# A change to a kernel

A Trainium2 kernel in raw Bass for eight cores. Each change is traced through the code before it is run; then its result is given, and at the end why.

## The inputs

From the reference program:

~~~python
kernel_name = 'mk_sandwich_d1_jaxref_1024_da26eb'
def setup_inputs(seed: int = 0):
    np.random.seed(seed)
    _w = jnp.asarray
    def _L0_attn_setup():
        import jax, jax.numpy as jnp
        import numpy as np
        import math
        EMB = 1024
        HEADS = 16
        W_STD = 0.02
        key = jax.random.key(seed)
        kx, kk, kq, kv, ku = jax.random.split(key, 5)
        b, t, e = (2, 2048, EMB)
        x = jax.random.normal(kx, (b, t, e), dtype=jnp.float32)
        Wk = jax.random.normal(kk, (e, e), dtype=jnp.float32) * W_STD
        Wq = jax.random.normal(kq, (e, e), dtype=jnp.float32) * W_STD
        lim = 1.0 / math.sqrt(e)
        Wv = jax.random.uniform(kv, (e, e), dtype=jnp.float32, minval=-lim, maxval=lim)
        Wu = jax.random.uniform(ku, (e, e), dtype=jnp.float32, minval=-lim, maxval=lim)
        bu = jnp.zeros((e,), dtype=jnp.float32)
        return {'x': x, 'Wk': Wk, 'Wq': Wq, 'Wv': Wv, 'Wu': Wu, 'bu': bu}
    _L0_attn_in = _L0_attn_setup()
    def _L0_ffn_setup():
        import jax, jax.numpy as jnp
        import numpy as np
        R = 64
        key = jax.random.key(seed)
        k1, k2, k3 = jax.random.split(key, 3)
        B, S, D_IN, D_OUT = (8, 4096, 1024, 1024)
        x = jax.random.normal(k1, (B, S, D_IN), dtype=jnp.float32)
        weight = jax.random.normal(k2, (D_OUT, D_IN), dtype=jnp.float32) * (1.0 / np.sqrt(D_IN))
        disha = jax.random.normal(k3, (R, D_OUT), dtype=jnp.float32) * 0.01
        return {'x': x, 'weight': weight, 'disha': disha}
    _L0_ffn_in = _L0_ffn_setup()
    _d = {
        "L0_attn_x": _L0_attn_in["x"],
        "L0_attn_Wk": _L0_attn_in["Wk"],
        "L0_attn_Wq": _L0_attn_in["Wq"],
        "L0_attn_Wv": _L0_attn_in["Wv"],
        "L0_attn_Wu": _L0_attn_in["Wu"],
        "L0_attn_bu": _L0_attn_in["bu"],
        "L0_ffn_weight": _L0_ffn_in["weight"],
        "L0_ffn_disha": _L0_ffn_in["disha"],
    }
    _x0 = _d["L0_attn_x"]
    _d["L0_attn_x"] = jax.random.normal(jax.random.fold_in(jax.random.key(seed), 1), (16, 2048, 1024), dtype=_x0.dtype)
    del _x0
    return _d
~~~

## The kernel

This version passes the check below. Parts that the changes do not touch are left out, as marked.

~~~python
import contextlib
import numpy as np
import ml_dtypes
import concourse.bass as bass
import concourse.mybir as mybir
from concourse.bass_utils import run_bass_kernel_spmd
F32 = mybir.dt.float32
BF16 = mybir.dt.bfloat16
AF = mybir.ActivationFunctionType
ALU = mybir.AluOpType
NB = 2
T = 2048
D = 1024
NTC = 16
NDC = 8
NFC = 8
NW = 4
NUN = NB * NW * NFC
NST = 16
NG = NUN * NST
NGL = NG - NFC * NST
NIT = NB * NTC
QR = 10
EPS = 1e-5
SCALE = 0.125
class Chain:
    def __init__(self, eng, sem):
        self.eng, self.sem, self.n = eng, sem, 0
    def tick(self, inst):
        inst.then_inc(self.sem, 1)
        self.n += 1
    def wait(self):
        self.eng.wait_ge(self.sem, self.n)
class Timetable:
    def __init__(self):
        self.order = []
        self.at = {}
        self.fill = [[] for _ in range(NG)]
        self.head = [[] for _ in range(4)]
# ... lines 40 to 43 left out
        for n in range(NG // 8 - 1):
            if n % 2 or 8 * n >= NGL:
                self.due.append((8 * n + 10, [("A", n)]))
        for tc in range(NTC):
            self.due.append((self.ln_step(tc) + 12, [("L", tc, 0), ("L", tc, 1)]))
        self.due.sort()
        for c in range(4):
            self.head[c] = [("K", 0, 0, c)]
            if c < 2:
                self.head[c] += [("Q", 0, c, 0)]
            self.head[c] += [("V", 0, 0, 2 * c), ("V", 0, 0, 2 * c + 1)]
            for g in self.head[c]:
                self.enter(g)
        for b in range(NB):
            for w in range(NW):
                self.window(b, w)
        n0 = NIT - 2
        self.tail = [("A", NG // 8 - 1), ("Y", n0, 0), ("Y", n0, 1), ("Y", n0 + 1, 0),
                     ("Y", n0 + 1, 1)]
        for g in self.tail:
            self.enter(g)
        self.services()
    def enter(self, g):
        self.at[g] = len(self.order)
        self.order.append(g)
    @staticmethod
    def step(s):
        if s < NGL:
            u, st = divmod(s, NST)
            return u, st // 8, st % 8
        sub, k = divmod(s - NGL, NST * NFC // 2)
        return NUN - NFC + k // 8, sub, k % 8
    @staticmethod
    def parts(g):
        if g[0] == "gap":
            return g[1]
        if g[0] == "K":
            return NDC - g[2]
        if g[0] == "Q":
            return g[3] + 1
        if g[0] == "A":
            return 2 if 8 * g[1] >= NGL else 4
        if g[0] in ("X", "L"):
            return 4
        return 16 if g[0] == "V" else 8
    @staticmethod
    def weight(g):
        return {"V": 0.5, "X": 0.28, "L": 0.28, "A": 0.28}.get(g[0], 1.0)
    def lay(self, groups, s0, s1):
        def attempt(rate):
            t, ends, due, out = float(s0), list(self.ends), list(self.due), []
            todo = list(groups)
            while todo or (due and due[0][0] < s1):
                if due and due[0][0] <= t:
                    now = due.pop(0)[1]
                elif todo:
                    now = [todo.pop(0)]
                else:
                    t = max(t, due[0][0])
                    continue
                for g in now:
                    if g[0] == "gap":
                        t += g[1]
                        continue
                    t = max(t, ends[-2] + 2)
                    n = self.parts(g)
                    took = max(n * self.weight(g) / rate, 1.0)
                    run = {}
                    for i in range(n):
                        run.setdefault(int(t + i * took / n), []).append(i)
                    out.append((g, run))
                    t += took
                    ends = [ends[-1], max(run)]
            return t, ends, due, out
        lo, hi = 0.5, 40.0
        for _ in range(30):
            mid = (lo + hi) / 2
            if attempt(mid)[0] > s1:
                lo = mid
            else:
                hi = mid
        _, self.ends, self.due, out = attempt(hi)
        for g, run in out:
            self.enter(g)
            for s, i in run.items():
                self.fill[s].append((g, i[0], i[-1] + 1))
            self.done[g] = max(run)
    @staticmethod
    def ln_step(tc):
        return NFC * NST * (1 + tc // 7) + 4 + 18 * (tc % 7)
    def window(self, b, w):
        wi = b * NW + w
        s0 = wi * NFC * NST
        y = [[("Y", (wi - 1) * 4 + t, h) for h in range(2)] for t in range(4)]
        x = [[("X", (wi - 1) * 4 + t, h) for h in range(2)] for t in range(4)]
        f = [[("F", (wi - 1) * 4 + t, h) for h in range(2)] for t in range(4)]
        if w == 0:
            late = [y[0], y[1] + x[0], f[0], y[2] + x[1], f[1], y[3] + x[2], f[2] + x[3],
                    [("gap", 2)] + f[3]]
            for fc in range(NFC):
                g = [("Q", b, 1, 0)] if b and fc == 0 else []
                if fc < 7:
                    g += [("K", b, fc + 1, q) for q in range(4)]
                    g += [("Q", b, 0, fc + 1), ("Q", b, 1, fc + 1)]
                p = fc // 2 + 1
                if p < 4:
                    g += [("V", b, p, 4 * (fc % 2) + i) for i in range(4)]
                if wi:
                    g += late[fc]
                lead = 5 if wi == 0 and fc == 0 else 0
                self.lay(g, s0 + fc * NST + lead, s0 + (fc + 1) * NST - 1)
        elif w < 3:
            q = [("Q", b, w + 1, fc) for fc in range(NFC)]
            self.due += [(s0 + 16 * fc - 15, [q[fc]]) for fc in range(2, NFC)]
            self.due.sort()
            self.lay([q[0], q[1]], s0, s0 + 14)
            gap = ("gap", 2)
            self.lay([*y[0], *y[1], gap, *x[0], gap, *f[0], *y[2], *x[1], gap, *f[1], *y[3], *x[2],
                      gap, *f[2], *x[3], gap, *f[3]], s0 + 15, s0 + 127)
        elif b + 1 < NB:
            gap = ("gap", 2)
            self.lay([], s0, s0 + 14)
            self.lay([*y[0], *y[1], *x[0], gap, *f[0], *y[2], *x[1], gap, *f[1], *y[3], *x[2], gap,
                      *f[2]], s0 + 15, s0 + 94)
            self.lay([*x[3]] + [("K", b + 1, 0, i) for i in range(4)] + [*f[3], ("Q", b + 1, 0, 0)]
                     + [("V", b + 1, 0, i) for i in range(8)], s0 + 94, s0 + 126)
        else:
            gap = ("gap", 2)
            n = NIT - 4
            self.lay([], s0, s0 + 14)
            yl, xl, fl = [[[(k, n + i, h) for h in range(2)] for i in range(2)] for k in "YXF"]
            self.lay([*y[0], *y[1], gap, *x[0], gap, *f[0], *y[2], *x[1], gap, *f[1], *y[3]],
                     s0 + 15, s0 + 73)
            self.lay([*x[2], gap, *f[2], *yl[0], *x[3], gap, *f[3], *yl[1], *xl[0], gap,
                      *fl[0], ("gap", 4), *xl[1], gap, *fl[1]], s0 + 74, s0 + 126)
    def services(self):
        self.dve = [[] for _ in range(NG + len(self.tail) + 1)]
# ... lines 181 to 187 left out
        def put(s, it):
            self.sp[s].append(it)
        def drain(s, upto=None, most=1):
            while chain and (most > 0 or upto in chain):
# ... lines 192 to 194 left out
                if it[0] in ("Lb", "Yb", "Ye", "Fb"):
                    self.pool[s].append(("rs", it[0], it[1]))
                if it[0] == "Fd":
                    put(min(s + 1, max(s, NG)), ("out", it[1]))
                    if it[1] + 2 < NIT:
                        put(min(s + 5, max(s, NG)), ("xo", it[1] + 2))
                elif it[0] == "Lc":
                    if it[1] + 1 < NTC:
                        put(s + 1, ("xl", it[1] + 1))
        def after(g, s):
            if g[0] == "V":
                self.dve[s].append(("ev", g))
                if g[3] == 7 and (g[2] + 2 < 4 or g[1] + 1 < NB):
                    nb, np_ = (g[1], g[2] + 2) if g[2] + 2 < 4 else (g[1] + 1, g[2] - 2)
                    self.pool[s].append(("wv", nb, np_))
            elif g[0] == "K":
                self.dve[s].append(("ev", g))
                if g[3] == 3:
                    nb, nf = (g[1], g[2] + 2) if g[2] + 2 < 8 else (g[1] + 1, g[2] - 6)
                    if nb < NB:
                        self.pool[s].append(("wk", nb, nf))
                        mask.append((s + 6, ("mk", nb, nf)))
            elif g[0] == "Q":
                self.dve[s].append(("ev", g))
                if g[2]:
                    i = self.wq_order.index((g[1], 0 if g[2] == 1 else g[2], g[3])) + 2
                    if i < len(self.wq_order):
                        self.pool[s].append(("wq", i))
                        mask.append((s + 6, ("mq", i)))
            elif g[0] == "Y":
                drain(s, ("Yc", g[1] - 1), 0)
                self.dve[s].append(("ev", g))
                chain.extend([("Ya", g[1])] if g[2] == 0 else
                             [(i, g[1]) for i in ("Yb", "Yc", "Yd", "Ye", "Yf")])
                if g[2] == 1:
                    if (g[1] + 2) // 4 == g[1] // 4 and g[1] + 2 < NIT - 2:
                        put(s + 1 if s < NG else s, ("ao", g[1] + 2))
            elif g[0] == "A":
                self.dve[s].append(("ev", g))
                u, sub, _ = self.step(8 * g[1])
                if not (8 * g[1] >= NGL and sub):
                    put(s + 1 if s < NG else s, ("ob", g[1]))
                if u % NFC == NFC - 1 and not (8 * g[1] >= NGL and sub):
                    n = u // NFC * 4 + (2 * sub if 8 * g[1] >= NGL else 0)
                    put(s + 3 if s < NG else s, ("ao", n))
                    put(s + 3 if s < NG else s, ("ao", n + 1))
            elif g[0] == "X":
                self.dve[s].append(("ev", g))
            elif g[0] == "L":
                self.dve[s].append(("ev", g))
                if g[2] == 1:
                    put(s + 1, ("ls", g[1]))
            else:
                drain(s, ("Fd", g[1] - 1), 0)
                self.dve[s].append(("ev", g))
                chain.extend([("Fa", g[1])] if g[2] == 0 else
                             [("Fb", g[1]), ("Fc", g[1]), ("Fd", g[1])])
        mask = [(0, ("mk", 0, 1)), (0, ("mq", 1)), (7, ("mk", 0, 2)), (7, ("mq", 2))]
        room = 0.0
        self.pool[0] = [("wk", 0, 2), ("wq", 2), ("wv", 0, 2)]
        for s in range(NG):
            u, st = divmod(s, NST)
            wi, fc = divmod(u, NFC)
            k = s - wi * NFC * NST
            if st % 8 == 7:
                self.dve[s].append(("norm", s // 8))
            if 8 <= s < 72 and s % 4 == 0:
                self.pool[s].append(("wu" if s < 40 else "wf", (s - 8) // 4 % 8))
            if wi == 0 and fc == 7 and st < 8:
                chain.append(("weff", st))
            if wi == 1 and k == 0:
                self.sp[s].append(("xo", 0))
                self.sp[s].append(("xo", 1))
# ... lines 268 to 292 left out
        self.rs_at = {}
        for items in self.pool:
            for it in items:
                if it[0] == "rs":
                    self.rs_at[(it[1], it[2])] = len(self.rs_at)
def build_nc():
    tt = Timetable()
    nc = bass.Bass("TRN2", target_bir_lowering=False)
    x_d = nc.dram_tensor("x", [NB, T, D], F32, kind="ExternalInput").ap()
    w_d = {k: nc.dram_tensor(k, [D, D], F32, kind="ExternalInput").ap()
           for k in ("wk", "wq", "wu", "wf")}
    w_d["wv"] = nc.dram_tensor("wv", [512, 2048], F32, kind="ExternalInput").ap()
    bu_d = nc.dram_tensor("bu", [1, D], F32, kind="ExternalInput").ap()
    disha_d = nc.dram_tensor("disha", [64, D], F32, kind="ExternalInput").ap()
    mku_d = nc.dram_tensor("mku", [128, 128], BF16, kind="ExternalInput").ap()
    mkl_d = nc.dram_tensor("mkl", [128, 128], BF16, kind="ExternalInput").ap()
    ln_d = nc.dram_tensor("ln_b", [T, D], BF16).ap()
    o_d = nc.dram_tensor("o_b", [2, D, 512], BF16).ap()
    out_d = nc.dram_tensor("out", [NB, T, D], F32, kind="ExternalOutput").ap()
    es = contextlib.ExitStack()
    def sb(name, shape, dt):
        return es.enter_context(nc.sbuf_tensor(name, shape, dt))
    def pst(name, n):
        return es.enter_context(nc.psum_tensor(name, [128, n], F32))
    def sem(name):
        return es.enter_context(nc.semaphore(name))
    kfm = sb("kfm", [128, NFC * T], BF16)
    vp = sb("vp", [128, NTC * 16 * 65], BF16)
    lnxt = sb("lnxt", [128, NDC * T], BF16)
    qf = sb("qf", [128, QR * 512], BF16)
    wut = sb("wut", [128, NDC * D], BF16)
    wft = sb("wft", [128, NDC * D], BF16)
    wkb = [sb(f"wkb{j}", [128, D], BF16) for j in range(2)]
    wqb = [sb(f"wqb{j}", [128, D], BF16) for j in range(2)]
    wvb = [sb(f"wvb{j}", [128, NDC * 256], BF16) for j in range(2)]
    pt = [sb(f"pt{j}", [128, 1024], BF16) for j in range(4)]
    ob = [sb(f"ob{j}", [128, 512], BF16) for j in range(2)]
    aot = [sb(f"aot{j}", [128, D], BF16) for j in range(2)]
    xt = [sb(f"xt{j}", [128, D], F32) for j in range(3)]
    yt = sb("yt", [128, D], F32)
    xt.append(yt)
    obt = [sb(f"obt{j}", [128, 512], BF16) for j in range(2)]
    lnt = sb("lnt", [128, D], BF16)
    ft = sb("ft", [128, D], F32)
    lnb = [sb(f"lnb{j}", [128, D], BF16) for j in range(3)]
    lnx2 = sb("lnx2", [128, D], BF16)
    bub = sb("bub", [128, D], F32)
    mku = sb("mku_s", [128, 128], BF16)
    mkl = sb("mkl_s", [128, 128], BF16)
# ... lines 342 to 344 left out
    def fam(pfx):
        t = sb(pfx, [128, 2 * 18], F32)
        return [dict(st=t[:, 18 * j:18 * j + 12], mv=t[:, 18 * j + 12:18 * j + 14],
                     mean=t[:, 18 * j + 12:18 * j + 13], var=t[:, 18 * j + 13:18 * j + 14],
                     rstd=t[:, 18 * j + 14:18 * j + 15], nb=t[:, 18 * j + 15:18 * j + 16],
                     ve=t[:, 18 * j + 16:18 * j + 17], nm=t[:, 18 * j + 17:18 * j + 18])
                for j in range(2)]
    fam1, famy, famx, famf = fam("fa"), fam("fy"), fam("fx"), fam("ff")
    psS = [pst("psS0", 1024), pst("psS1", 1024)]
    psO = [pst("psO0", 512), pst("psO1", 512)]
    psF = [pst("psF0", 512), pst("psF1", 512)]
    lnp = [lnb[0], lnb[1], lnb[2], lnx2]
    d2 = aot[0]
    ld_mask, ld_bu, ld_disha = sem("ld_mask"), sem("ld_bu"), sem("ld_disha")
    ld_wk = [sem(f"ld_wk{j}") for j in range(2)]
    ld_wq = [sem(f"ld_wq{j}") for j in range(2)]
    ld_wv = [sem(f"ld_wv{j}") for j in range(2)]
    ld_wu, ld_wf = sem("ld_wu"), sem("ld_wf")
    m_wk, m_wq, d2_rdy, weff = sem("m_wk"), sem("m_wq"), sem("d2_rdy"), sem("weff")
    ld_x = [sem(f"ld_x{j}") for j in range(4)]
    ln1_st, ln1a, ln1b = sem("ln1_st"), sem("ln1a"), sem("ln1b")
    idn_v, tr_mm, tr_ev = sem("idn_v"), sem("tr_mm"), sem("tr_ev")
    st_ln = sem("st_ln")
    ln_ld1 = sem("ln_ld1")
    ones_v = sem("ones_v")
    s_mm, p_exp, av_mm, nrm = sem("s_mm"), sem("p_exp"), sem("av_mm"), sem("nrm")
    f_mm, f_ev = sem("f_mm"), sem("f_ev")
    st_ob = [sem(f"st_ob{j}") for j in range(2)]
    ld_ao = [sem(f"ld_ao{j}") for j in range(2)]
    t_x, t_xe, t_f = sem("t_x"), sem("t_xe"), sem("t_f")
    ln2_b, o_rdy = sem("ln2_b"), sem("o_rdy")
# ... lines 376 to 380 left out
    def sync_program(e):
        def lnx_dst(tc):
            return lnxt[:].rearrange("p (dc t) -> p dc t", dc=NDC)[:, :, tc * 128:(tc + 1) * 128]
# ... lines 384 to 395 left out
        for s in range(NG + len(tt.tail) + 1):
            for it in tt.sp[s]:
                if it[0] == "ao":
# ... lines 399 to 402 left out
                    if n >= 2:
                        e.wait_ge(f_mm, tt.at[("Y", n - 2, 1)] + 1)
                    done = 64 * (wi + 1) if wi < NB * NW - 1 else 64 * (wi + 1 + t // 2)
                    e.wait_ge(st_ob[0], done)
# ... lines 407 to 410 left out
                elif it[0] == "ob":
# ... lines 412 to 415 left out
                    q0, nq = (2 * sub, 2) if 8 * n >= NGL else (0, 4)
                    e.wait_ge(f_ev, tt.at[("A", n)] + 1)
                    if fc == 0 and wi >= 2:
                        e.wait_ge(f_mm, tt.at[("Y", (wi - 2) * 4 + 3, 1)] + 1)
                    e.dma_start(o_d[wi % 2, fc * 128:(fc + 1) * 128, q0 * 128:(q0 + nq) * 128],
                                obt[k % 2][:, 0:nq * 128]).then_inc(st_ob[k % 2], 16)
# ... lines 422 to 426 left out
                elif it[0] == "ls":
                    tc = it[1]
                    e.wait_ge(f_ev, tt.at[("L", tc, 1)] + 1)
                    e.dma_start(ln_d[tc * 128:(tc + 1) * 128, :], lnt[:]).then_inc(st_ln, 16)
                elif it[0] == "xo":
                    n = it[1]
                    if n < 2:
                        e.wait_ge(ln1a, NTC)
                    else:
                        e.wait_ge(st_out[n % 2], 16 * (n // 2))
                    e.dma_start(xt[n % 2][:], x_d[n // NTC, (n % NTC) * 128:(n % NTC + 1) * 128, :]
                                ).then_inc(ld_x[n % 2], 16)
                elif it[0] == "xl":
                    tc = it[1]
                    if tc == 0:
                        e.wait_ge(ln1a, NTC)
                    else:
                        e.wait_ge(ln1b, tc)
                    e.dma_start(xt[2][:], x_d[1, tc * 128:(tc + 1) * 128, :]).then_inc(ld_x[2], 16)
                else:
                    tc = it[1]
                    e.wait_ge(st_ln, 16 * (tc + 1))
                    if tc == 0:
                        e.wait_ge(f_mm, tt.at[("Q", 0, 3, 7)] + 1)
                    e.dma_start(lnx_dst(tc), ln_d[tc * 128:(tc + 1) * 128, :]
                                .rearrange("p (dc t) -> p dc t", dc=NDC)).then_inc(ln_ld1, 16)
        for j in range(2):
            e.wait_ge(st_out[j], 16 * NIT // 2)
    def pe_program(e):
        def s_step(s):
# ... lines 457 to 459 left out
            if u == 0 and sub == 0:
                e.wait_ge(f_ev, max(tt.at[("Q", 0, 0, 0)], tt.at[("K", 0, 0, (2 * j + 1) // 4)]) + 1)
            elif sub == 0 and j == 0:
                e.wait_ge(f_ev, max(tt.at[("Q", b, w, fc)], tt.at[("K", b, fc, 3)]) + 1)
            if s >= 2:
                e.wait_ge(p_exp, s - 1)
# ... lines 466 to 475 left out
        def av_step(s):
            u, sub, j = tt.step(s)
            b, w, fc = u // 32, (u // 8) % 4, u % 8
            n = s // 8
            ps, p = psO[n % 2], pt[s % 4]
            if s == 0:
                e.wait_ge(ones_v, 1)
            if j == 0 and n >= 2:
                e.wait_ge(nrm, n - 1)
            if u == 0 and sub == 0:
                e.wait_ge(f_ev, tt.at[("V", 0, 0, j)] + 1)
            elif sub == 0 and j == 0 and w == 0 and fc % 2 == 0:
                e.wait_ge(f_ev, tt.at[("V", b, fc // 2, 7)] + 1)
            e.wait_ge(p_exp, s + 1)
            for i in range(2):
                kc = 2 * j + i
                for h in range(2):
                    for qb in range(2):
                        v0 = (kc * 16 + fc * 2 + h) * 65
                        c0 = (h * 2 + qb) * 66
                        m = e.matmul(ps[:, c0:c0 + 65],
                                     p[:, h * 512 + i * 256 + qb * 128:
                                       h * 512 + i * 256 + (qb + 1) * 128],
                                     vp[:, v0:v0 + 65],
                                     start=(kc == 0 and h == 0 and qb == 0), stop=(kc == NTC - 1),
                                     skip_group_check=True)
            m.then_inc(av_mm, 1)
        def ln_wait(b, c):
            if b == 0:
                e.wait_ge(tr_ev, 8 * (c + 1))
            else:
                e.wait_ge(ln_ld1, 64 * (c + 1))
        def group(g, lo, hi):
            gi = tt.at[g]
            ps = psF[gi % 2]
            if lo == 0 and gi >= 2:
                e.wait_ge(f_ev, gi - 1)
            if g[0] == "K":
                _, b, fc, q = g
                if lo == 0:
                    e.wait_ge(m_wk, b * NFC + fc + 1)
                    if fc == 0:
                        ln_wait(b, q)
                for i in range(lo, hi):
                    dc = fc + i
# ... lines 521 to 523 left out
            elif g[0] == "Q":
                _, b, w, fc = g
                qi = tt.wq_order.index((b, 0 if w == 1 else w, fc))
                if lo == 0:
                    e.wait_ge(m_wq, qi + 1)
                    if fc == 0 and w < 2:
                        ln_wait(b, w)
                for i in range(lo, hi):
                    m = e.matmul(ps[:, :], wqb[qi % 2][:, i * 128:(i + 1) * 128],
                                 lnxt[:, i * T + w * 512:i * T + (w + 1) * 512],
                                 start=(i == 0), stop=(i == fc))
            elif g[0] == "V":
                _, b, p, tp = g
                if lo == 0:
                    e.wait_ge(ld_wv[p % 2], 16 * (b * 2 + p // 2 + 1))
                    if p == 0:
                        ln_wait(b, tp // 2)
                for i in range(lo, hi):
                    k, dc = divmod(i, NDC)
                    t0 = dc * T + (2 * tp + k) * 128
                    m = e.matmul(ps[:, k * 256:(k + 1) * 256], lnxt[:, t0:t0 + 128],
                                 wvb[p % 2][:, dc * 256:(dc + 1) * 256],
                                 start=(i == 0), stop=(dc == NDC - 1), skip_group_check=True)
            elif g[0] == "A":
                n = g[1]
                u, sub, _ = tt.step(8 * n)
                q0 = 2 * sub if 8 * n >= NGL else 0
                e.wait_ge(nrm, n + 1)
                for i in range(lo, hi):
                    m = e.matmul(ps[:, i * 128:(i + 1) * 128],
                                 ob[u % 2][:, (q0 + i) * 128:(q0 + i + 1) * 128], idn[:],
                                 start=(i == 0), stop=True, skip_group_check=True)
            elif g[0] in ("X", "L"):
                _, n, half = g
                src = lnb[2] if g[0] == "X" else lnb[n % 2]
                if lo == 0:
                    e.wait_ge(ln2_b if g[0] == "X" else ln1b, n + 1)
                for i in range(lo, hi):
                    dc = 4 * half + i
                    m = e.matmul(ps[:, i * 128:(i + 1) * 128], src[:, dc * 128:(dc + 1) * 128],
                                 idn[:], start=(i == 0), stop=True, skip_group_check=True)
            elif g[0] == "Y":
                _, n, half = g
                src, q0 = aot[n % 2], 0
                if n >= NIT - 2:
                    src, q0 = wvb[0], (n % 2) * D
                    if lo == 0:
                        e.wait_ge(f_ev, tt.at[("A", NG // 8 - 1)] + 1)
                elif lo == 0:
                    e.wait_ge(ld_ao[n % 2], 16 * (n // 2 + 1))
                    e.wait_ge(ld_wu, 128)
                for i in range(lo, hi):
                    m = e.matmul(ps[:, :], src[:, q0 + i * 128:q0 + (i + 1) * 128],
                                 wut[:, i * D + half * 512:i * D + (half + 1) * 512],
                                 start=(i == 0), stop=(i == NDC - 1))
            else:
                _, n, half = g
                if lo == 0:
                    e.wait_ge(f_ev, tt.at[("X", n, 1)] + 1)
                    e.wait_ge(weff, 8)
                for i in range(lo, hi):
# ... lines 585 to 587 left out
            if hi == tt.parts(g):
                m.then_inc(f_mm, 1)
        def turn(tc):
            for h in range(2):
# ... lines 592 to 606 left out
        for i, g in enumerate(first):
# ... lines 608 to 610 left out
            if i in (4, 8):
                s_step(i // 2 - 2)
                s_step(i // 2 - 1)
        e.wait_ge(tr_ev, 2 * NTC)
        def paired(s):
            return s // (NFC * NST) % NW == 0
# ... lines 617 to 651 left out
    def act_program(e):
        def normalise(tc):
            e.wait_ge(ln1_st, tc + 1)
            if tc >= 4:
                e.wait_ge(tr_mm, 2 * (tc - 3))
            f = fam1[tc % 2]
            e.activation(lnp[tc % 4][:], xt[tc % 4][:], AF.Identity, bias=f["nb"],
                         scale=f["rstd"]).then_inc(ln1a, 1)
        def turned(tc):
            for h in range(2):
                e.wait_ge(tr_mm, 2 * tc + h + 1)
                dst = lnxt[:].rearrange("p (dc t) -> p dc t", dc=NDC)
                e.activation(dst[:, 4 * h:4 * h + 4, tc * 128:(tc + 1) * 128],
                             psO[h][:, :].rearrange("p (dc t) -> p dc t", dc=4), AF.Copy
                             ).then_inc(tr_ev, 1)
        def exp(s):
            e.wait_ge(s_mm, s + 1)
            if s >= 4:
                e.wait_ge(av_mm, s - 3)
            e.activation(pt[s % 4][:, :], psS[s % 2][:, :], AF.Exp, scale=SCALE
                         ).then_inc(p_exp, 1)
# ... lines 673 to 687 left out
    def dve_program(e):
        own = Chain(e, dve_own)
        def stats(f, src):
            e.bn_stats(f["st"][:, 0:6], src[:, 0:512])
            own.tick(e.bn_stats(f["st"][:, 6:12], src[:, 512:1024]))
        def moments(f):
            own.wait()
            own.tick(e.bn_aggr(f["mv"], f["st"]))
            own.wait()
            e.tensor_scalar(f["ve"], f["var"], EPS, None, ALU.add).then_inc(v_rdy, 1)
        def evict(g):
            gi = tt.at[g]
            ps = psF[gi % 2]
            e.wait_ge(f_mm, gi + 1)
            if g[0] == "K":
                _, b, fc, q = g
                if b:
                    e.wait_ge(s_mm, ((b * NW - 1) * NFC + fc + 1) * NST)
                op = e.tensor_copy(kfm[:, fc * T + q * 512:fc * T + (q + 1) * 512], ps[:, :])
            elif g[0] == "Q":
                _, b, w, fc = g
                u = (b * NW + w) * NFC + fc
                if u >= QR:
                    e.wait_ge(s_mm, (u - QR + 1) * NST)
                op = e.tensor_copy(qf[:, (u % QR) * 512:(u % QR + 1) * 512], ps[:, :])
            elif g[0] == "V":
                _, b, p, tp = g
                if b:
                    e.wait_ge(av_mm, ((b * NW - 1) * NFC + 2 * p + 2) * NST)
                op = e.tensor_copy(
                    vp[:].rearrange("p (tc g c) -> p tc g c", tc=NTC, g=16)
                    [:, 2 * tp:2 * tp + 2, 4 * p:4 * p + 4, 0:64],
                    ps[:, :].rearrange("p (tc g c) -> p tc g c", tc=2, g=4))
            elif g[0] == "A":
                k = a_order.index(g[1])
                w = 128 * tt.parts(g)
                u, sub, _ = tt.step(8 * g[1])
                if 8 * g[1] >= NGL and sub:
                    fc = u % NFC
                    op = e.tensor_copy(wvb[0][:].rearrange("p (t c) -> p t c", t=2)
                                       [:, :, fc * 128:(fc + 1) * 128],
                                       ps[:, 0:w].rearrange("p (t c) -> p t c", t=2))
                else:
                    if k >= 2:
                        e.wait_ge(st_ob[k % 2], 16 * (k // 2))
                    op = e.tensor_copy(obt[k % 2][:, 0:w], ps[:, 0:w])
            elif g[0] == "X":
                _, n, h = g
                if n and h == 0:
                    e.wait_ge(f_mm, tt.at[("F", n - 1, 1)] + 1)
                elif n == 0 and h == 0:
                    e.wait_ge(tr_mm, 2 * NTC)
                op = e.tensor_copy(lnx2[:, h * 512:(h + 1) * 512], ps[:, :])
            elif g[0] == "L":
# ... lines 742 to 745 left out
            elif g[0] == "Y":
# ... lines 747 to 749 left out
                elif h == 0:
                    e.wait_ge(ln1a, NTC)
                op = e.tensor_tensor(yt[:, h * 512:(h + 1) * 512], ps[:, :],
                                     bub[:, h * 512:(h + 1) * 512], ALU.add)
            else:
# ... lines 755 to 757 left out
                op = e.tensor_copy(ft[:, h * 512:(h + 1) * 512], ps[:, :])
            op.then_inc(f_ev, 1)
        def norm(n):
            u, sub, _ = tt.step(8 * n)
            ps, j = psO[n % 2], n % 2
            o4 = ps[:, 0:264].rearrange("p (h qb c) -> p h qb c", h=2, qb=2)
            e.wait_ge(av_mm, (n + 1) * 8)
            own.tick(e.reciprocal(rct[j][:].rearrange("p (h qb) -> p h qb", h=2),
                                  o4[:, :, :, 64]))
            own.wait()
            if 8 * n >= NGL:
                if n - 2 >= NGL // 8:
                    e.wait_ge(f_mm, tt.at[("A", n - 2)] + 1)
                else:
                    e.wait_ge(f_mm, tt.at[("A", 2 * (u - 2) + 1)] + 1)
            elif u >= 2 and sub == 0:
                e.wait_ge(f_mm, tt.at[("A", 2 * (u - 2) + 1)] + 1)
            e.tensor_tensor(ob[u % 2][:, sub * 256:(sub + 1) * 256].rearrange(
                                "p (qb h s) -> p h qb s", qb=2, h=2),
# ... lines 777 to 779 left out
        def mask_wk(b, fc):
            n = b * NFC + fc
            e.wait_ge(ld_wk[n % 2], 16 * (n // 2 + 1))
            e.tensor_mul(wkb[n % 2][:, 0:128], wkb[n % 2][:, 0:128], mkl[:]).then_inc(m_wk, 1)
        def mask_wq(i):
            fc = tt.wq_order[i][2]
            e.wait_ge(ld_wq[i % 2], 16 * (i // 2 + 1))
            c = wqb[i % 2][:, fc * 128:(fc + 1) * 128]
            e.tensor_mul(c, c, mku[:]).then_inc(m_wq, 1)
        def ln1_head(tc):
            f = fam1[tc % 2]
            e.wait_ge(ld_x[tc % 4], 16 * (tc // 4 + 1))
            if tc >= 2:
                e.wait_ge(ln1a, tc - 1)
            stats(f, xt[tc % 4])
            moments(f)
            e.tensor_scalar(f["nm"], f["mean"], -1.0, None, ALU.mult).then_inc(v_rdy, 1)
# ... lines 797 to 815 left out
        for s in range(NG + len(tt.tail) + 1):
            for it in tt.dve[s]:
# ... lines 818 to 832 left out
                elif it[0] == "La":
                    tc = it[1]
                    e.wait_ge(ld_x[2], 64 + 16 * (tc + 1))
                    if tc == 0:
                        e.wait_ge(ln1a, NTC)
                    e.bn_stats(fam1[tc % 2]["st"][:, 0:6], xt[2][:, 0:512])
                elif it[0] == "Lb":
# ... lines 840 to 842 left out
                elif it[0] == "Lc":
# ... lines 844 to 846 left out
                    if tc < 2:
                        e.wait_ge(tr_mm, 2 * NTC)
                    else:
                        e.wait_ge(f_mm, tt.at[("L", tc - 2, 1)] + 1)
                    e.tensor_scalar(lnb[tc % 2][:], xt[2][:], f["mean"], f["rstd"],
                                    ALU.subtract, ALU.mult).then_inc(ln1b, 1)
                elif it[0] == "Ya":
                    n = it[1]
                    e.wait_ge(f_ev, tt.at[("Y", n, 0)] + 1)
                    e.bn_stats(famy[n % 2]["st"][:, 0:6], yt[:, 0:512])
                elif it[0] == "Yb":
                    n = it[1]
                    f = famy[n % 2]
                    e.wait_ge(f_ev, tt.at[("Y", n, 1)] + 1)
                    own.tick(e.bn_stats(f["st"][:, 6:12], yt[:, 512:1024]))
                    moments(f)
# ... lines 863 to 866 left out
                    e.tensor_scalar(f["nb"], f["mean"], f["rstd"], -1.0, ALU.mult, ALU.mult)
# ... lines 868 to 879 left out
                elif it[0] == "Yf":
# ... lines 881 to 885 left out
                    elif n:
                        e.wait_ge(f_mm, tt.at[("X", n - 1, 1)] + 1)
                    else:
                        e.wait_ge(tr_mm, 2 * NTC)
                    e.tensor_scalar(lnb[2][:], xt[n % 2][:], f["mean"], f["rstd"],
                                    ALU.subtract, ALU.mult).then_inc(ln2_b, 1)
# ... lines 892 to 901 left out
                    own.tick(e.tensor_scalar(f["nb"], f["mean"], f["rstd"],
                                             famy[n % 2]["nb"], ALU.mult, ALU.subtract))
                    own.wait()
                    own.tick(e.tensor_scalar(x[:], x[:], f["nb"], None, ALU.subtract))
# ... lines 906 to 908 left out
                elif it[0] == "Fa":
                    n = it[1]
                    e.wait_ge(f_ev, tt.at[("F", n, 0)] + 1)
                    e.bn_stats(famf[n % 2]["st"][:, 0:6], ft[:, 0:512])
                elif it[0] == "Fb":
                    n = it[1]
                    f = famf[n % 2]
                    e.wait_ge(f_ev, tt.at[("F", n, 1)] + 1)
                    own.tick(e.bn_stats(f["st"][:, 6:12], ft[:, 512:1024]))
                    moments(f)
# ... lines 919 to 922 left out
                    own.tick(e.tensor_scalar(f["nb"], f["mean"], f["rstd"],
                                             famy[n % 2]["nb"], ALU.mult, ALU.subtract))
                    own.wait()
                    own.tick(e.tensor_scalar(x[:], x[:], f["nb"], None, ALU.subtract))
# ... lines 927 to 932 left out
    def pool_program(e):
        def load_wk(b, fc):
            n = b * NFC + fc
            if n >= 2:
                pb, pf = divmod(n - 2, NFC)
                e.wait_ge(f_mm, tt.at[("K", pb, pf, 3)] + 1)
            e.dma_start(wkb[n % 2][:, 0:(NDC - fc) * 128],
                        w_d["wk"][fc * 128:(fc + 1) * 128, fc * 128:D]).then_inc(ld_wk[n % 2], 16)
        def load_wq(i):
            fc = tt.wq_order[i][2]
            if i >= 2:
                pb, pw, pf = tt.wq_order[i - 2]
                e.wait_ge(f_mm, tt.at[("Q", pb, 1 if pw == 0 else pw, pf)] + 1)
            e.dma_start(wqb[i % 2][:, 0:(fc + 1) * 128],
                        w_d["wq"][fc * 128:(fc + 1) * 128, 0:(fc + 1) * 128]
                        ).then_inc(ld_wq[i % 2], 16)
        def load_wv(b, p):
            n = b * 4 + p
            if n >= 2:
                e.wait_ge(f_mm, tt.at[("V", (n - 2) // 4, (n - 2) % 4, 7)] + 1)
            e.dma_start(wvb[n % 2][:], w_d["wv"][p * 128:(p + 1) * 128, :]
                        ).then_inc(ld_wv[n % 2], 16)
        own = Chain(e, pool_own)
        own.tick(e.memset(mhalf[:], -0.5))
        own.wait()
        for tc in range(NTC):
            f = fam1[tc % 2]
            e.wait_ge(v_rdy, 2 * tc + 2)
            if tc >= 2:
                e.wait_ge(ln1a, tc - 1)
            own.tick(e.tensor_tensor(f["rstd"], f["ve"], mhalf[:], ALU.pow))
            own.wait()
            e.tensor_tensor(f["nb"], f["nm"], f["rstd"], ALU.mult).then_inc(ln1_st, 1)
            if tc in (1, 9):
                load_wk(0, tc // 8)
                load_wq(tc // 8)
            if tc in (3, 11):
                load_wv(0, tc // 8)
        for s in range(NG + len(tt.tail) + 1):
            for it in tt.pool[s]:
                if it[0] == "wk":
                    load_wk(it[1], it[2])
                elif it[0] == "wq":
                    load_wq(it[1])
                elif it[0] == "wv":
                    load_wv(it[1], it[2])
                elif it[0] in ("wu", "wf"):
                    k, i = it
# ... lines 981 to 984 left out
                else:
                    k = tt.rs_at[(it[1], it[2])]
                    f = {"Lb": fam1, "Yb": famy, "Ye": famx, "Fb": famf, "Ta": famf}[it[1]][it[2] % 2]
                    e.wait_ge(v_rdy, 2 * NTC + k + 1)
                    e.tensor_tensor(f["rstd"], f["ve"], mhalf[:], ALU.pow).then_inc(r_rdy, 1)
    with es, nc.Block() as block:
# ... lines 991 to 994 left out
        block.sync(sync_program)
    return nc
_NC_CACHE = None
def kernel(L0_attn_x, L0_attn_Wk, L0_attn_Wq, L0_attn_Wv, L0_attn_Wu,
           L0_attn_bu, L0_ffn_weight, L0_ffn_disha):
    global _NC_CACHE
    x = np.ascontiguousarray(np.asarray(L0_attn_x, dtype=np.float32))
    wk = np.asarray(L0_attn_Wk, dtype=np.float32).reshape(8, 128, 8, 128)
    wk = np.ascontiguousarray(wk.transpose(0, 3, 2, 1)).reshape(D, D)
    wq = np.asarray(L0_attn_Wq, dtype=np.float32).reshape(8, 128, 8, 128)
    wq = np.ascontiguousarray(wq.transpose(0, 3, 2, 1)).reshape(D, D)
    wv = np.asarray(L0_attn_Wv, dtype=np.float32).reshape(4, 256, 8, 128)
    wv = np.ascontiguousarray(wv.transpose(0, 3, 2, 1)).reshape(512, 2048)
    wu = np.ascontiguousarray(np.asarray(L0_attn_Wu, dtype=np.float32).T)
    bu = np.ascontiguousarray(np.asarray(L0_attn_bu, dtype=np.float32)).reshape(1, D)
    wf = np.ascontiguousarray(np.asarray(L0_ffn_weight, dtype=np.float32).T)
    dh = np.ascontiguousarray(np.asarray(L0_ffn_disha, dtype=np.float32))
    mku = np.triu(np.ones((128, 128), dtype=np.float32)).astype(ml_dtypes.bfloat16)
    mkl = np.tril(np.ones((128, 128), dtype=np.float32)).astype(ml_dtypes.bfloat16)
    if _NC_CACHE is None:
        _NC_CACHE = build_nc()
    nc = _NC_CACHE
# ... lines 1017 to 1026 left out
~~~

## The check

Each version is built for the chip and then run in the instruction-level simulator with its race detector on. The run must end, and the outputs must be finite and agree with the reference within bounds. A version can fail by a data race, a semaphore race, a deadlock, NaN or inf, wrong values, a read of memory that it has not written, or a refusal by the build. The simulator fills memory that was never written with NaN and refuses most reads of bytes that still belong to an earlier tile. The race detector takes semaphore waits and drains, with what follows from them, as order. Queue order serves between TensorE's matmuls and transposes, except in the row-tile case below; on another engine it does not order a compute instruction's write after an earlier compute instruction's read, whatever the distance. It also counts as data races, when nothing orders them, two engines on one PSUM bank and 32-partition quadrant, reads included; two matmuls from different row tiles of one tiling mode into one bank and quadrant; and two Pool instructions in which different Q7 cores both read or both write the same 16 partitions, the cores being counted from each operand's start partition. A wait on an engine's compute instruction covers its earlier compute instructions. Most reads of SBUF or PSUM bytes last written under another tensor's name are refused, padding included.

## Change 1, to the kernel above

~~~diff
--- before.py
+++ after.py
@@ -21,6 +21,7 @@
 NGL = NG - NFC * NST
 NIT = NB * NTC
 QR = 10
+NVH = 10
 EPS = 1e-5
 SCALE = 0.125
 class Chain:
@@ -51,7 +52,7 @@
             self.head[c] = [("K", 0, 0, c)]
             if c < 2:
                 self.head[c] += [("Q", 0, c, 0)]
-            self.head[c] += [("V", 0, 0, 2 * c), ("V", 0, 0, 2 * c + 1)]
+            self.head[c] += [("V", 0, 0, 4 * c + i) for i in range(4) if 4 * c + i < NVH]
             for g in self.head[c]:
                 self.enter(g)
         for b in range(NB):
@@ -85,10 +86,10 @@
             return 2 if 8 * g[1] >= NGL else 4
         if g[0] in ("X", "L"):
             return 4
-        return 16 if g[0] == "V" else 8
+        return 8
     @staticmethod
     def weight(g):
-        return {"V": 0.5, "X": 0.28, "L": 0.28, "A": 0.28}.get(g[0], 1.0)
+        return {"X": 0.28, "L": 0.28, "A": 0.28}.get(g[0], 1.0)
     def lay(self, groups, s0, s1):
         def attempt(rate):
             t, ends, due, out = float(s0), list(self.ends), list(self.due), []
@@ -142,15 +143,16 @@
                     [("gap", 2)] + f[3]]
             for fc in range(NFC):
                 g = [("Q", b, 1, 0)] if b and fc == 0 else []
+                if wi == 0 and fc == 0:
+                    g += [("V", 0, 0, tc) for tc in range(NVH, NTC)]
                 if fc < 7:
                     g += [("K", b, fc + 1, q) for q in range(4)]
                     g += [("Q", b, 0, fc + 1), ("Q", b, 1, fc + 1)]
-                p = fc // 2 + 1
-                if p < 4:
-                    g += [("V", b, p, 4 * (fc % 2) + i) for i in range(4)]
+                if 1 <= fc < 4:
+                    g += [("V", b, 1, tc) for tc in range(NTC) if tc % 3 == fc - 1]
                 if wi:
                     g += late[fc]
-                lead = 5 if wi == 0 and fc == 0 else 0
+                lead = 2 if wi == 0 and fc == 0 else 0
                 self.lay(g, s0 + fc * NST + lead, s0 + (fc + 1) * NST - 1)
         elif w < 3:
             q = [("Q", b, w + 1, fc) for fc in range(NFC)]
@@ -163,10 +165,11 @@
         elif b + 1 < NB:
             gap = ("gap", 2)
             self.lay([], s0, s0 + 14)
-            self.lay([*y[0], *y[1], *x[0], gap, *f[0], *y[2], *x[1], gap, *f[1], *y[3], *x[2], gap,
-                      *f[2]], s0 + 15, s0 + 94)
-            self.lay([*x[3]] + [("K", b + 1, 0, i) for i in range(4)] + [*f[3], ("Q", b + 1, 0, 0)]
-                     + [("V", b + 1, 0, i) for i in range(8)], s0 + 94, s0 + 126)
+            self.lay([*y[0], *y[1], gap, *x[0], gap, *f[0], *y[2], *x[1]], s0 + 14, s0 + 62)
+            v = [("V", b + 1, 0, tc) for tc in range(NTC)]
+            k = [("K", b + 1, 0, q) for q in range(4)]
+            self.lay([*v[0:3], *f[1], *v[3:5], *y[3], *v[5:7], *x[2], *k[0:2], *f[2], *x[3], *v[7:12],
+                      *k[2:4], *f[3], *v[12:16], ("Q", b + 1, 0, 0)], s0 + 65, s0 + 126)
         else:
             gap = ("gap", 2)
             n = NIT - 4
@@ -204,9 +207,8 @@
         def after(g, s):
             if g[0] == "V":
                 self.dve[s].append(("ev", g))
-                if g[3] == 7 and (g[2] + 2 < 4 or g[1] + 1 < NB):
-                    nb, np_ = (g[1], g[2] + 2) if g[2] + 2 < 4 else (g[1] + 1, g[2] - 2)
-                    self.pool[s].append(("wv", nb, np_))
+                if g[3] == NTC - 1 and (g[2] == 0 or g[1] + 1 < NB):
+                    self.pool[s].append(("wv", g[1] + g[2], 1 - g[2]))
             elif g[0] == "K":
                 self.dve[s].append(("ev", g))
                 if g[3] == 3:
@@ -251,7 +253,7 @@
                              [("Fb", g[1]), ("Fc", g[1]), ("Fd", g[1])])
         mask = [(0, ("mk", 0, 1)), (0, ("mq", 1)), (7, ("mk", 0, 2)), (7, ("mq", 2))]
         room = 0.0
-        self.pool[0] = [("wk", 0, 2), ("wq", 2), ("wv", 0, 2)]
+        self.pool[0] = [("wk", 0, 2), ("wq", 2)]
         for s in range(NG):
             u, st = divmod(s, NST)
             wi, fc = divmod(u, NFC)
@@ -301,7 +303,7 @@
     x_d = nc.dram_tensor("x", [NB, T, D], F32, kind="ExternalInput").ap()
     w_d = {k: nc.dram_tensor(k, [D, D], F32, kind="ExternalInput").ap()
            for k in ("wk", "wq", "wu", "wf")}
-    w_d["wv"] = nc.dram_tensor("wv", [512, 2048], F32, kind="ExternalInput").ap()
+    w_d["wv"] = nc.dram_tensor("wv", [256, 4096], F32, kind="ExternalInput").ap()
     bu_d = nc.dram_tensor("bu", [1, D], F32, kind="ExternalInput").ap()
     disha_d = nc.dram_tensor("disha", [64, D], F32, kind="ExternalInput").ap()
     mku_d = nc.dram_tensor("mku", [128, 128], BF16, kind="ExternalInput").ap()
@@ -324,7 +326,7 @@
     wft = sb("wft", [128, NDC * D], BF16)
     wkb = [sb(f"wkb{j}", [128, D], BF16) for j in range(2)]
     wqb = [sb(f"wqb{j}", [128, D], BF16) for j in range(2)]
-    wvb = [sb(f"wvb{j}", [128, NDC * 256], BF16) for j in range(2)]
+    wvb = sb("wvb", [128, NDC * 512], BF16)
     pt = [sb(f"pt{j}", [128, 1024], BF16) for j in range(4)]
     ob = [sb(f"ob{j}", [128, 512], BF16) for j in range(2)]
     aot = [sb(f"aot{j}", [128, D], BF16) for j in range(2)]
@@ -358,7 +360,7 @@
     ld_mask, ld_bu, ld_disha = sem("ld_mask"), sem("ld_bu"), sem("ld_disha")
     ld_wk = [sem(f"ld_wk{j}") for j in range(2)]
     ld_wq = [sem(f"ld_wq{j}") for j in range(2)]
-    ld_wv = [sem(f"ld_wv{j}") for j in range(2)]
+    ld_wv = sem("ld_wv")
     ld_wu, ld_wf = sem("ld_wu"), sem("ld_wf")
     m_wk, m_wq, d2_rdy, weff = sem("m_wk"), sem("m_wq"), sem("d2_rdy"), sem("weff")
     ld_x = [sem(f"ld_x{j}") for j in range(4)]
@@ -483,9 +485,9 @@
             if j == 0 and n >= 2:
                 e.wait_ge(nrm, n - 1)
             if u == 0 and sub == 0:
-                e.wait_ge(f_ev, tt.at[("V", 0, 0, j)] + 1)
-            elif sub == 0 and j == 0 and w == 0 and fc % 2 == 0:
-                e.wait_ge(f_ev, tt.at[("V", b, fc // 2, 7)] + 1)
+                e.wait_ge(f_ev, tt.at[("V", 0, 0, 2 * j + 1)] + 1)
+            elif sub == 0 and j == 0 and w == 0 and fc % 4 == 0:
+                e.wait_ge(f_ev, tt.at[("V", b, fc // 4, NTC - 1)] + 1)
             e.wait_ge(p_exp, s + 1)
             for i in range(2):
                 kc = 2 * j + i
@@ -533,17 +535,14 @@
                                  lnxt[:, i * T + w * 512:i * T + (w + 1) * 512],
                                  start=(i == 0), stop=(i == fc))
             elif g[0] == "V":
-                _, b, p, tp = g
+                _, b, p, tc = g
                 if lo == 0:
-                    e.wait_ge(ld_wv[p % 2], 16 * (b * 2 + p // 2 + 1))
+                    e.wait_ge(ld_wv, 32 * (b * 2 + p + 1))
                     if p == 0:
-                        ln_wait(b, tp // 2)
+                        ln_wait(b, tc // 4)
                 for i in range(lo, hi):
-                    k, dc = divmod(i, NDC)
-                    t0 = dc * T + (2 * tp + k) * 128
-                    m = e.matmul(ps[:, k * 256:(k + 1) * 256], lnxt[:, t0:t0 + 128],
-                                 wvb[p % 2][:, dc * 256:(dc + 1) * 256],
-                                 start=(i == 0), stop=(dc == NDC - 1), skip_group_check=True)
+                    m = e.matmul(ps[:, :], lnxt[:, i * T + tc * 128:i * T + (tc + 1) * 128],
+                                 wvb[:, i * 512:(i + 1) * 512], start=(i == 0), stop=(i == NDC - 1))
             elif g[0] == "A":
                 n = g[1]
                 u, sub, _ = tt.step(8 * n)
@@ -566,7 +565,7 @@
                 _, n, half = g
                 src, q0 = aot[n % 2], 0
                 if n >= NIT - 2:
-                    src, q0 = wvb[0], (n % 2) * D
+                    src, q0 = wvb, (n % 2) * D
                     if lo == 0:
                         e.wait_ge(f_ev, tt.at[("A", NG // 8 - 1)] + 1)
                 elif lo == 0:
@@ -711,20 +710,20 @@
                     e.wait_ge(s_mm, (u - QR + 1) * NST)
                 op = e.tensor_copy(qf[:, (u % QR) * 512:(u % QR + 1) * 512], ps[:, :])
             elif g[0] == "V":
-                _, b, p, tp = g
+                _, b, p, tc = g
                 if b:
-                    e.wait_ge(av_mm, ((b * NW - 1) * NFC + 2 * p + 2) * NST)
+                    e.wait_ge(av_mm, ((b * NW - 1) * NFC + 4 * p + 4) * NST)
                 op = e.tensor_copy(
                     vp[:].rearrange("p (tc g c) -> p tc g c", tc=NTC, g=16)
-                    [:, 2 * tp:2 * tp + 2, 4 * p:4 * p + 4, 0:64],
-                    ps[:, :].rearrange("p (tc g c) -> p tc g c", tc=2, g=4))
+                    [:, tc, 8 * p:8 * p + 8, 0:64],
+                    ps[:, :].rearrange("p (g c) -> p g c", g=8))
             elif g[0] == "A":
                 k = a_order.index(g[1])
                 w = 128 * tt.parts(g)
                 u, sub, _ = tt.step(8 * g[1])
                 if 8 * g[1] >= NGL and sub:
                     fc = u % NFC
-                    op = e.tensor_copy(wvb[0][:].rearrange("p (t c) -> p t c", t=2)
+                    op = e.tensor_copy(wvb[:, 0:2 * D].rearrange("p (t c) -> p t c", t=2)
                                        [:, :, fc * 128:(fc + 1) * 128],
                                        ps[:, 0:w].rearrange("p (t c) -> p t c", t=2))
                 else:
@@ -947,11 +946,13 @@
                         w_d["wq"][fc * 128:(fc + 1) * 128, 0:(fc + 1) * 128]
                         ).then_inc(ld_wq[i % 2], 16)
         def load_wv(b, p):
-            n = b * 4 + p
-            if n >= 2:
-                e.wait_ge(f_mm, tt.at[("V", (n - 2) // 4, (n - 2) % 4, 7)] + 1)
-            e.dma_start(wvb[n % 2][:], w_d["wv"][p * 128:(p + 1) * 128, :]
-                        ).then_inc(ld_wv[n % 2], 16)
+            n = b * 2 + p
+            if n:
+                e.wait_ge(f_mm, tt.at[("V", (n - 1) // 2, (n - 1) % 2, NTC - 1)] + 1)
+            for k in range(2):
+                e.dma_start(wvb[:, k * 2048:(k + 1) * 2048],
+                            w_d["wv"][p * 128:(p + 1) * 128, k * 2048:(k + 1) * 2048]
+                            ).then_inc(ld_wv, 16)
         own = Chain(e, pool_own)
         own.tick(e.memset(mhalf[:], -0.5))
         own.wait()
@@ -966,8 +967,8 @@
             if tc in (1, 9):
                 load_wk(0, tc // 8)
                 load_wq(tc // 8)
-            if tc in (3, 11):
-                load_wv(0, tc // 8)
+            if tc == 3:
+                load_wv(0, 0)
         for s in range(NG + len(tt.tail) + 1):
             for it in tt.pool[s]:
                 if it[0] == "wk":
@@ -1003,8 +1004,8 @@
     wk = np.ascontiguousarray(wk.transpose(0, 3, 2, 1)).reshape(D, D)
     wq = np.asarray(L0_attn_Wq, dtype=np.float32).reshape(8, 128, 8, 128)
     wq = np.ascontiguousarray(wq.transpose(0, 3, 2, 1)).reshape(D, D)
-    wv = np.asarray(L0_attn_Wv, dtype=np.float32).reshape(4, 256, 8, 128)
-    wv = np.ascontiguousarray(wv.transpose(0, 3, 2, 1)).reshape(512, 2048)
+    wv = np.asarray(L0_attn_Wv, dtype=np.float32).reshape(2, 512, 8, 128)
+    wv = np.ascontiguousarray(wv.transpose(0, 3, 2, 1)).reshape(256, 4096)
     wu = np.ascontiguousarray(np.asarray(L0_attn_Wu, dtype=np.float32).T)
     bu = np.ascontiguousarray(np.asarray(L0_attn_bu, dtype=np.float32)).reshape(1, D)
     wf = np.ascontiguousarray(np.asarray(L0_ffn_weight, dtype=np.float32).T)
~~~

### Trace

1. The diff, hunk by hunk.
- Constant `NVH = 10`.
- Head lists: V groups 0..9 are spread over c = 0..2.
- `parts` and `weight`: V becomes 8 parts at weight 1.
- First-window lay: V(0,0,10..15) at fc 0; p = 1 groups by `tc % 3 == fc - 1` at fc 1..3; lead 5 becomes 2.
- Window w = 3, b = 0: K, Q and V of the next batch are interleaved from s0+65.
- `after`: the trigger for "wv" becomes `g[3] == NTC - 1`; the initial pool "wv" is removed.
- DRAM `wv` becomes [256, 4096]; `wvb` becomes one [128, 4096] bf16 tensor; `ld_wv` becomes one semaphore.
- `av_step` waits name V(0,0,2j+1) and V(b, fc//4, 15).
- `group` V: 8 matmuls of 512 columns into one psF bank.
- Tail Y source and the A eviction use `wvb`.
- V eviction: `vp` at one tc and 8 heads.
- `load_wv`: two DMAs, wait on V(.., 15); the prologue loads only once, at tc 3.
- Host reshape of `wv`.

2. Space and layout. The old pair held 2 × 2048 × 2 = 8192 bytes per partition; the new `wvb` holds 4096 × 2 = 8192. The host array reshapes (2, 512, 8, 128) and transposes to (2, 128, 8, 512), that is 256 rows of 4096; row p*128+partition, column dc*512+c. The matmul reads `wvb[:, i * 512:(i + 1) * 512]` for dc = i. The two DMAs cover columns 0..2047 and 2048..4095, so every byte read has a writer. They cast fp32 to bf16 and are issued from the Pool queue; the Trainium skill's DMA page ties casts to that path. Layout closes.

3. V matmul and eviction. One output of 512 fp32 is 2 KiB, exactly a bank of `psF`. `start=(i == 0)` and `stop=(i == NDC - 1)` bracket eight matmuls in one accumulation group. Eviction writes `[:, tc, 8 * p:8 * p + 8, 0:64]`, 8 × 64 = 512 elements per partition, from `"p (g c) -> p g c"` with g = 8. Shapes agree, and p = 0, 1 cover the 16 heads. `f_mm` still ticks once per group at `hi == tt.parts(g)`, now 8. Closed.

4. Semaphore counts. Each load adds 32, so n = 0, 1, 2, 3 end at 32, 64, 96, 128. V waits for `32 * (b * 2 + p + 1)`, the total of both DMAs and of all earlier loads. Could the count be made up by a later load? Load n waits for f_mm of a V group of load n-1, and that group began only after the full count of load n-1. The waited totals are therefore sound.

5. First trips of the order. Head: c = 0 enters V0..3, c = 1 V4..7, c = 2 V8, V9, c = 3 none. The fc = 0 lay then begins with V10..V15. Thus V(0,0,15) is truly the last p = 0 group of batch 0. Its `after` appends ("wv", 0, 1), and `load_wv(0, 1)` has n = 1 and waits for f_mm of V(0,0,15). All 16 readers of the p = 0 weights are finished by then, since matmuls complete in program order per the Trainium skill's TensorE page. This reload is ordered.

6. Middle trips, p = 1. The rule is `[("V", b, 1, tc) for tc in range(NTC) if tc % 3 == fc - 1]`.
- fc = 1: tc = 0, 3, 6, 9, 12, 15.
- fc = 2: tc = 1, 4, 7, 10, 13.
- fc = 3: tc = 2, 5, 8, 11, 14.
Since 15 % 3 = 0, V(0,1,15) is the sixth p = 1 group, not the sixteenth. `lay` pops `todo` in order and only inserts due A, L and Q groups, so nothing moves it later. The last one is V(0,1,14).

7. Does any code take 15 as the last? In `after`: `if g[3] == NTC - 1 and (g[2] == 0 or g[1] + 1 < NB)`. For V(0,1,15), g[2] = 1 and g[1] + 1 = 1 < 2, so ("wv", 1, 0) goes to the pool at the step in fc = 1 where V(0,1,15) ends, about step 31 at the latest. There `load_wv(1, 0)` has n = 2 and waits for `tt.at[("V", 0, 1, 15)] + 1`. It then overwrites both halves of `wvb` with the p = 0 weights. V(0,1,1), V(0,1,4) and eight more groups at fc = 2 and 3 still read p = 1 weights from the same bytes.

8. Is that DMA held back by anything else? Pool issues in order, and the items before it in the schedule are wk, wq, wu and wv loads; the wk and wq loads wait for `f_mm` of K and Q groups already scheduled. The printed rs items belong to later layer-norm work: `ln_step` begins at 128. None waits for V(0,1,14). On the other side, the PE's wait for these groups is `ld_wv >= 64`, met before V(0,1,0). No wait puts the ten reads before the write, so there are two unordered accesses to `wvb`. If the DMA lands early, the V values for ten token chunks are also wrong.

9. The same assumption in `av_step`. For fc = 4 it waits `tt.at[("V", b, fc // 4, NTC - 1)] + 1`, that is V(b,1,15), evicted in fc = 1. The fc = 4 step reads heads 8 and 9 of `vp` over all tc, including tc = 14, evicted later by DVE. `s_step` for fc = 4 waits for K(b,4,3) and Q(b,0,4), which precede the fc = 3 V groups in `g`. A later psF reuse could imply the eviction through `f_ev >= gi - 1`, but that depends on left-out PE loop lines. This is a possible second race, behind the first.

10. Batch 1. V(1,0,0..15) run in ascending order, so `load_wv(1, 1)` after V(1,0,15) is sound. Evictions wait `av_mm >= (24 + 4) * 16 = 448` for p = 0, and the groups start at s0+65 = 449. The steps they need precede them in the timetable, subject to the AV lag in left-out lines. After V(1,1,15) no reload is issued, as g[1] + 1 = 2.

11. First-unit AV against V10..V15, as a deadlock question. Twelve groups are laid over steps 2..15 with V first, at a little above one step each, so V11 falls near step 3 and V15 near 8. `av_step` j = 7 needs V15. The AV lag is in the left-out part of `pe_program`, so no fault can be asserted there.

12. Tail. A evictions write `wvb[:, 0:2 * D]`, viewed as (t, c) with t = 2; each writes 2 × 128 columns. Y reads `src = wvb` at `(n % 2) * D` under the same tensor name, after the f_ev wait for the last A. The last V reads are in window 4, long before. Closed.

13. Weighing. The early reload of step 7 follows from 15 % 3 = 0 alone and holds on every schedule. It is met in the first window, ahead of the possible `vp` race of step 9. Wrong values could follow from it, but the race detector sees the unordered DMA write against the matmul reads first. The forecast is a data race on `wvb`.

Verdict before the run: it fails with a data race (chance of passing: 3 in 100).

### Result

The version deadlocked.

~~~text
DeadlockException: Deadlock detected!
simulate(): machine quiescent with 5 timeline(s) still parked — deadlock:
  Core 0: PE waits for DVE, DVE waits for PE.
  Core 0: PE is stuck at I-553 (EventSemaphore, just before kernel.py:498): f_ev (Sem132) is 20 and must be >= 22. DVE I-22072 (TensorCopy, kernel.py:716) would add 1, but comes 9 instructions after I-22063, where DVE is stuck; 459 more instructions would add to it.
  Core 0: DVE is stuck at I-22063 (EventSemaphore, just before kernel.py:764): av_mm (Sem129) is 7 and must be >= 8. PE I-562 (Matmult, kernel.py:498) would add 1, but comes 9 instructions after I-553, where PE is stuck; 1016 more instructions would add to it.
  Core 0: ACT is stuck at I-18819 (EventSemaphore, just before kernel.py:670): s_mm (Sem127) is 10 and must be >= 11. PE I-588 (Matmult, kernel.py:474) would add 1, but comes 35 instructions after I-553, where PE is stuck; 1013 more instructions would add to it.
  Core 0: PL is stuck at I-25386 (EventSemaphore, just before kernel.py:953): f_mm (Sem131) is 20 and must be >= 22. PE I-573 (Matmult, kernel.py:544) would add 1, but comes 20 instructions after I-553, where PE is stuck; 459 more instructions would add to it.
  Core 0: SP is stuck at I-25800 (EventSemaphore, just before kernel.py:422): f_ev (Sem132) is 20 and must be >= 31. DVE I-22072 (TensorCopy, kernel.py:716) would add 1, but comes 9 instructions after I-22063, where DVE is stuck; 459 more instructions would add to it.
~~~

## Trying a fix

PE is stuck in `av_step(7)`, which waits for V(0,0,15): order index 21, so `f_ev` >= 22. `f_ev` is 20, so V14 is unevicted. DVE is stuck in `norm(0)` on `av_mm` >= 8, which only that AV step supplies, and PL on V15's `f_mm`. With `NVH = 10`, the twelve groups of the fc = 0 lay end V13 in step 5, V14 in step 7 and V15 in step 8; PE.I-573 shows V14 issued after `av_step(7)`. The repair must finish V15 by step 5: twelve head groups, then a separate lay of V12..15 over steps 2..5. Step 7's early reload, with step 9's early wait, is the second slip: `tc % 3` issues V(0,1,15) sixth. Ascending slices of 5, 6 and 5 put it last.

~~~diff
--- before.py
+++ after.py
@@ -22,5 +22,5 @@
 NIT = NB * NTC
 QR = 10
-NVH = 10
+NVH = 12
 EPS = 1e-5
 SCALE = 0.125
@@ -145,13 +145,14 @@
                 g = [("Q", b, 1, 0)] if b and fc == 0 else []
                 if wi == 0 and fc == 0:
-                    g += [("V", 0, 0, tc) for tc in range(NVH, NTC)]
+                    self.lay([("V", 0, 0, tc) for tc in range(NVH, NTC)], s0 + 2, s0 + 6)
                 if fc < 7:
                     g += [("K", b, fc + 1, q) for q in range(4)]
                     g += [("Q", b, 0, fc + 1), ("Q", b, 1, fc + 1)]
                 if 1 <= fc < 4:
-                    g += [("V", b, 1, tc) for tc in range(NTC) if tc % 3 == fc - 1]
+                    g += [("V", b, 1, tc) for tc in range((NTC * (fc - 1) + 1) // 3,
+                                                            (NTC * fc + 1) // 3)]
                 if wi:
                     g += late[fc]
-                lead = 2 if wi == 0 and fc == 0 else 0
+                lead = 6 if wi == 0 and fc == 0 else 0
                 self.lay(g, s0 + fc * NST + lead, s0 + (fc + 1) * NST - 1)
         elif w < 3:
~~~

V12 to V15 take one step each, 2 to 5, so their evictions precede `norm(0)` at step 7 and V15 is issued before `av_step(7)`. Q(0,0,1) still starts by step 13, likely before `s_step(16)`. The reload and the fc = 4 AV wait now name the true last p = 1 group. The remaining risk is the denser window 3 timetable and its layer-norm chain, whose placement rests on left-out lines; it was never reached. Chance of passing: 77 in 100.

The patched version passed the check.

The run confirms that PE and DVE now pass AV step 7 and that the check ends clean; the patched version was not run on a chip. The patch cures the deadlock and gives up part of the change: twelve V groups, not ten, stand before the schedule. The p = 1 slices cure the reload order by the code, but no run tested them alone. That `s_step(16)` follows step 13 rests on left-out lines.

## Why change 1 failed

The rule comes from the code and the message: an in-order queue cannot pass its own wait. An eviction that another engine needs before it can satisfy that wait has to stand earlier in the queue. PE's own queue breaks the rule as well: `f_mm` is 20 and its next increment, I-573, comes after `av_step(7)`, so the matmuls of V14 and V15 stand behind PE's wait for the eviction of V15. Before the change, the head held all eight two-chunk V groups of p = 0, so no such eviction shared the schedule with `norm(0)`.

The second fault, never reached, has its own rule: a reload has to wait for the last reader in issue order, not for the highest chunk number. Before the change, each p ended with tp = 7, so the two agreed.

The Trainium skill's TensorE page keeps MATMULs in program order, and it gives VectorE a strict FIFO, so a chip would hang on the first fault too (not run).

The trace in hindsight. Step 11 went wrong: "The AV lag is in the left-out part of `pe_program`, so no fault can be asserted there." It assumed that the lag decides. The printed lists suffice: `norm(0)` sits in `dve[7]`, `after` puts a V eviction in `dve[s]`, and `dve_program` walks s upward. Step 11's own "V15 near 8" puts that eviction behind `norm(0)`, whatever the lag.

Step 13 therefore ranked wrongly: the reload fault of steps 6 and 7 lies at schedule steps 16 and later and is never reached. By the code it is real, though no run showed it. In the patched version V(0,1,15) is the last p = 1 group, which also removes the suspicion of step 9. Step 8 misreads `ln_step`, whose first value is 132 and not 128; nothing turns on it.

To carry over. When work moves from a prologue into a timed schedule, compare the step of each moved eviction with the earlier items on the same engine's list that wait, through another engine, for that very eviction. Check the producer too: the matmuls of the moved group have to be issued before the wait on the same engine that needs their eviction.
